# A change to a kernel

A Trainium2 kernel in raw Bass. Each change is traced through the code before it is run; then its result is given, and at the end why.

## The inputs

The reference program's inputs, by name, type and shape:

~~~text
x: float32 [8, 256, 160]
ctx_2048: float32 [8, 512, 256]
L0_xattn_Wq: float32 [160, 160]
L0_xattn_Wk: float32 [160, 256]
L0_xattn_Wv: float32 [160, 256]
L0_xattn_Wk_ip: float32 [160, 256]
L0_xattn_Wv_ip: float32 [160, 256]
L0_xattn_Wo: float32 [160, 160]
L0_xattn_bo: float32 [160]
L1_xattn_a1_wq: float32 [160, 1280]
L1_xattn_a1_wk: float32 [160, 1280]
L1_xattn_a1_wv: float32 [160, 1280]
L1_xattn_a1_wo: float32 [1280, 160]
L1_xattn_a1_bo: float32 [160]
L1_xattn_a2_wq: float32 [160, 1280]
L1_xattn_a2_wk: float32 [256, 1280]
L1_xattn_a2_wv: float32 [256, 1280]
L1_xattn_a2_wo: float32 [1280, 160]
L1_xattn_a2_bo: float32 [160]
L1_xattn_ff_w1: float32 [160, 1280]
L1_xattn_ff_b1: float32 [1280]
L1_xattn_ff_w2: float32 [640, 160]
L1_xattn_ff_b2: float32 [160]
L1_xattn_ln1_g: float32 [160]
L1_xattn_ln1_b: float32 [160]
L1_xattn_ln2_g: float32 [160]
L1_xattn_ln2_b: float32 [160]
L1_xattn_ln3_g: float32 [160]
L1_xattn_ln3_b: float32 [160]
~~~

## The kernel

This version passes the check below. Parts that the changes do not touch are left out, as marked.

~~~python
import numpy as np
import concourse.bass as bass
from concourse import mybir
from contextlib import ExitStack
FP32 = mybir.dt.float32
FP32R = mybir.dt.float32r
BF16 = mybir.dt.bfloat16
ALU = mybir.AluOpType
ACT = mybir.ActivationFunctionType
AX = mybir.AxisListType
B, SQ, C = 8, 256, 160
SK, CC = 512, 256
TEXT = 77
HEADS = 20
D0 = C // HEADS
D1 = 64
INNER = HEADS * D1
FF = 4 * C
P = 128
QT = SQ // P
REST = C - P
EXT = 3 * REST
PAIRS = HEADS // 2
EPS = 1e-5
N_TERMS = [(0, 0, P), (1, 0, P), (0, 1, P), (2, 2, EXT)]
CTX_TERMS = [(0, 0, P), (1, 1, P), (2, 0, P), (3, 1, P), (0, 2, P), (1, 3, P)]
def wait(eng, sem, value):
    if isinstance(value, int) and value <= 0:
        return
    eng.wait_ge(sem, value)
def over_batches(eng, body):
    body(0)
    with eng.Fori(1, B - 1) as b:
        body(b)
    body(B - 1)
def is_last(b):
    return isinstance(b, int) and b == B - 1
def split_weights(nc, sems, staging, pieces):
    loaded, rounded, done = sems
    def load(sp):
        for k, (src, rows, _, _, _) in enumerate(pieces):
            wait(sp, done, k - 1)
            sp.dma_start(staging[0:rows, k % 2, 0:src.shape[1]], src).then_inc(loaded[k % 2], 16)
    def high(act):
        for k, (src, rows, hi, _, _) in enumerate(pieces):
            act.wait_ge(loaded[k % 2], 16 * (k // 2 + 1))
            nc.scalar.activation(hi, staging[0:rows, k % 2, 0:src.shape[1]], ACT.Copy).then_inc(rounded, 1)
    def low(dve):
        for k, (src, rows, hi, lo, lo_rows) in enumerate(pieces):
            r0, r1 = lo_rows
            dve.wait_ge(rounded, k + 1)
            minus = lo if lo_rows != (0, rows) else hi
            nc.vector.tensor_tensor(lo, staging[r0:r1, k % 2, 0:src.shape[1]], minus.bitcast(FP32),
                                    ALU.subtract).then_inc(done, 1)
    return load, high, low
def n_weight_pieces(src_main, src_ext, slots):
    return [(src_main, P, slots[:, 0, :], slots[:, 1, :], (0, P)),
            (src_ext, EXT, slots[0:EXT, 2, :], slots[REST:2 * REST, 2, :], (REST, 2 * REST))]
class LayerNorm:
    def __init__(self, nc, ctx, tag, xs, ident, n_terms, gains, bias_rows, psum):
        sb = lambda name, shape, dt: ctx.enter_context(nc.sbuf_tensor(f"{tag}_{name}", shape, dt))
        sem = lambda name: ctx.enter_context(nc.semaphore(f"{tag}_{name}"))
        self.nc, self.xs, self.ident, self.nt, self.gains, self.rows, self.psum = (
            nc, xs, ident, n_terms, gains, bias_rows, psum)
        self.stats = sb("stats", [P, QT, 6], FP32)
        self.mv = sb("mv", [P, QT, 2], FP32)
# ... lines 67 to 82 left out
    def pool_setup(self, pool):
        self.nc.gpsimd.memset(self.half[:], -0.5).then_inc(self.half_set, 1)
        pool.wait_ge(self.half_set, 1)
    def dve_stats(self, dve, m):
        nc = self.nc
        for qt in range(QT):
            last = nc.vector.bn_stats(self.stats[:, qt], self.xs[:, m, qt])
        last.then_inc(self.stats_chain, 1)
        wait(dve, self.stats_chain, 2 * m + 1)
        nc.vector.memset(self.aggregated[:], 0.0)
        for qt in range(QT):
            last = nc.vector.bn_aggr(self.mv[:, qt], self.stats[:, qt])
        last.then_inc(self.stats_chain, 1)
        wait(dve, self.stats_chain, 2 * m + 2)
        nc.vector.tensor_scalar(self.var[:], self.mv[:, :, 1], EPS, None, ALU.add).then_inc(self.var_ready, 1)
    def pool_rstd(self, pool, m):
        pool.wait_ge(self.var_ready, m + 1)
        self.nc.gpsimd.tensor_tensor(self.rstd[:], self.var[:], self.half[:], ALU.pow).then_inc(self.rstd_ready, 1)
    def dve_xhat(self, dve, m):
        nc = self.nc
        dve.wait_ge(self.rstd_ready, m + 1)
        for qt in range(QT):
            scalars = (self.mv[:, qt, 0:1], self.rstd[:, qt:qt + 1])
            nc.vector.tensor_scalar(self.xhat[:, qt, 0:C], self.xs[:, m, qt], *scalars, ALU.subtract, ALU.mult)
            for r in range(1, 3):
                last = nc.vector.tensor_scalar(self.xhat[:, qt, P + r * REST:P + (r + 1) * REST],
                                               self.xs[:, m, qt, P:C], *scalars, ALU.subtract, ALU.mult)
        last.then_inc(self.xhat_ready, 1)
        dve.wait_ge(self.xhat_ready, m + 1)
        nc.vector.tensor_tensor(self.xs[:, m], self.xs[:, m], self.rows, ALU.add).then_inc(self.biased, 1)
    def pe_transpose(self, pe, m):
        nc = self.nc
        pe.wait_ge(self.xhat_ready, m + 1)
        for qt in range(QT):
            nc.tensor.transpose(self.psum[:, qt * P:(qt + 1) * P], self.xhat[:, qt, 0:P], self.ident)
        for qt in range(QT):
            last = nc.tensor.transpose(self.psum[0:EXT, SQ + qt * P:SQ + (qt + 1) * P],
                                       self.xhat[:, qt, P:P + EXT], self.ident)
        last.then_inc(self.t_ready, 1)
    def dve_n32(self, dve, m):
        nc = self.nc
        dve.wait_ge(self.t_ready, m + 1)
        g, gains = self.gains, nc.vector.tensor_scalar
        gains(self.n32[:, 0], self.psum[:, 0:SQ], g[:, 0:1], g[:, 1:2], ALU.mult, ALU.add)
        gains(self.n32[0:EXT, 1], self.psum[0:EXT, SQ:2 * SQ], g[0:EXT, 2:3], g[0:EXT, 3:4],
              ALU.mult, ALU.add).then_inc(self.n32_ready, 1)
    def act_hi(self, act, m):
        nc = self.nc
        act.wait_ge(self.n32_ready, m + 1)
        nc.scalar.activation(self.nt[:, 0], self.n32[:, 0], ACT.Copy)
        nc.scalar.activation(self.nt[0:EXT, 2], self.n32[0:EXT, 1], ACT.Copy).then_inc(self.n_hi, 1)
    def dve_lo(self, dve, m):
        nc = self.nc
        dve.wait_ge(self.n_hi, m + 1)
        nc.vector.tensor_tensor(self.nt[:, 1], self.n32[:, 0], self.nt[:, 0].bitcast(FP32), ALU.subtract)
        lo = self.nt[2 * REST:EXT, 2]
        nc.vector.tensor_tensor(lo, self.n32[2 * REST:EXT, 1], lo.bitcast(FP32),
                                ALU.subtract).then_inc(self.n_ready, 1)
def attention_layer(nc, tag, xs, ident, dram, ctx_t):
    cross = ctx_t is not None
    NK = SK if cross else SQ
    KT = NK // P
    KB = KT // 2
    NB = 2 * KB
    NS = 2 * QT if cross else 2
    KSLOTS = 4 if cross else 3
    K_TERMS = CTX_TERMS if cross else N_TERMS
    SCALE = float(D1) ** -0.5
    total = PAIRS * B
    with ExitStack() as ctx:
        sb = lambda name, shape, dt: ctx.enter_context(nc.sbuf_tensor(f"{tag}_{name}", shape, dt))
        ps = lambda name, shape: ctx.enter_context(nc.psum_tensor(f"{tag}_{name}", shape, FP32))
        sem = lambda name: ctx.enter_context(nc.semaphore(f"{tag}_{name}"))
        wq = sb("wq", [P, 3, INNER], FP32R)
        wk = sb("wk", [P, KSLOTS, INNER], FP32R)
        wv = sb("wv", [P, KSLOTS, INNER], FP32R)
        wo = sb("wo", [P, PAIRS, C], FP32)
        gains = sb("gains", [P, 4], FP32)
        bo_rows = sb("bo_rows", [P, QT, C], FP32)
        staging = sb("staging", [P, 2, INNER], FP32)
        ones = sb("ones", [P, D1], FP32)
        nt = sb("nt", [P, 3, SQ], FP32R)
        q1 = sb("q1", [P, 2, 2, SQ], FP32R)
        k1 = sb("k1", [P, 2, 2, NK], FP32R)
        q2 = sb("q2", [P, 2, 2, SQ], FP32R)
        k2 = sb("k2", [P, 2, 2, NK], FP32R)
        v = sb("v", [P, KT, INNER], FP32)
        negmax = sb("negmax", [P, 2, QT, 2], FP32)
        probs = sb("probs", [P, 2, 2, KT, SQ], FP32)
        half_sum = sb("half_sum", [P, 2, 2, 2, SQ], FP32)
        key_sum = sb("key_sum", [P, 2, 2, SQ], FP32)
        recip = sb("recip", [P, SQ], FP32)
        ot = sb("ot", [P, 2, SQ], FP32)
        if cross:
            ct32 = sb("ct32", [P, 2, NK], FP32)
            ct = sb("ct", [P, 4, NK], FP32R)
        pa, pb, pv, py = ps("pa", [P, 512]), ps("pb", [P, 512]), ps("pv", [P, 512]), ps("py", [P, 512])
        pscore = ps("pscore", [P, 2, 512])
        pst = ps("pst", [P, 2, 512])
        loaded = [sem("loaded0"), sem("loaded1")]
        rounded, w_done, small_in = sem("rounded"), sem("w_done"), sem("small_in")
        zeroed, ones_set = sem("zeroed"), sem("ones_set")
        ctx_in, c_hi, c_ready = sem("ctx_in"), sem("c_hi"), sem("c_ready")
        q_ready, q_hi, q_split = sem("q_ready"), sem("q_hi"), sem("q_split")
        k_ready, k_hi, k_split = sem("k_ready"), sem("k_hi"), sem("k_split")
        v_ready, v_copied = sem("v_ready"), sem("v_copied")
        score_ready, max_done = sem("score_ready"), sem("max_done")
        max_turned, max_placed, rows_set = sem("max_turned"), sem("max_placed"), sem("rows_set")
        st_ready, exp_done = sem("st_ready"), sem("exp_done")
        half_done, sum_ready = sem("half_done"), sem("sum_ready")
        pv_done, recip_done, ot_ready = sem("pv_done"), sem("recip_done"), sem("ot_ready")
        y_acc, y_taken = sem("y_acc"), sem("y_taken")
        ln = LayerNorm(nc, ctx, f"{tag}_ln", xs, ident, nt, gains, bo_rows[:], pa)
        pieces = n_weight_pieces(dram["wq"], dram["wq_ext"], wq)
        if cross:
            for w, src in ((wk, dram["wk"]), (wv, dram["wv"])):
                for half in range(2):
# ... lines 200 to 204 left out
        def runs(b, t, lag):
            return not isinstance(b, int) or 0 <= PAIRS * b + t - lag < total
        def tail(body):
            for t in range(PAIRS, PAIRS + 4):
                body(B - 1, t)
        own = [slice(h * D1, (h + 1) * D1) for h in range(2)]
        other = [slice((1 - h) * D1, (2 - h) * D1) for h in range(2)]
        extra = [slice((1 - h) * D1, (1 - h) * D1 + 2) for h in range(2)]
        block = ctx.enter_context(nc.Block())
        @block.sync
        def _(sp):
            sp.dma_start(gains[:], dram["gains"]).then_inc(small_in, 16)
            sp.dma_start(bo_rows[:], dram["bo_rows"]).then_inc(small_in, 16)
            sp.dma_start(wo[:], dram["wo"]).then_inc(small_in, 16)
            if cross:
                sp.dma_start(ct32[:], ctx_t[0]).then_inc(ctx_in, 16)
            load_w(sp)
            if cross:
                with sp.Fori(1, B) as b:
                    sp.wait_ge(c_ready, b)
                    sp.dma_start(ct32[:], ctx_t[b]).then_inc(ctx_in, 16)
        @block.tensor
        def _(pe):
            mm = nc.tensor.matmul
            def scores(b, t, which):
                g1, par = PAIRS * b + t - 1, (t - 1) % 2
                for i in which:
                    n = NS * g1 + i
                    wait(pe, max_done, n - 1)
                    if cross:
                        last = mm(pscore[:, i % 2, :], q1[:, par, i // QT, (i % QT) * P:(i % QT + 1) * P],
                                  k1[:, par, i // QT, :], start=True, stop=True)
                    else:
                        for qt in range(QT):
                            last = mm(pscore[:, i % 2, qt * NK:(qt + 1) * NK], q1[:, par, i, qt * P:(qt + 1) * P],
                                      k1[:, par, i, :], start=True, stop=True)
                    last.then_inc(score_ready, 1)
            def values(b, t, kb):
                bank = (pa, pb)[kb]
                acts = ct if cross else nt
                for j in range(2):
                    kt = 2 * kb + j
                    for i, (ws, xs_, rows) in enumerate(K_TERMS):
                        last = mm(bank[:, j * 256:(j + 1) * 256], acts[0:rows, xs_, kt * P:(kt + 1) * P],
                                  wv[0:rows, ws, t * P:t * P + 256], start=i == 0, stop=i == len(K_TERMS) - 1)
                last.then_inc(v_ready, 1)
            def step(b, t):
                g = PAIRS * b + t
                if runs(b, t, 2):
                    g2, par = g - 2, t % 2
                    wait(pe, max_placed, g2 + 1)
                    for h in range(2):
                        for kb in range(KB):
                            n = h * KB + kb
                            wait(pe, exp_done, NB * g2 + n - 1)
                            for j in range(2):
                                out = pst[:, n % 2, j * SQ:(j + 1) * SQ]
                                keys = slice((2 * kb + j) * P, (2 * kb + j + 1) * P)
                                mm(out, k1[:, par, h, keys], q1[:, par, h, :], start=True, stop=False)
                                last = mm(out, k2[:, par, h, keys], q2[:, par, h, :], start=False, stop=True)
                            last.then_inc(st_ready, 1)
                if runs(b, t, 1):
                    wait(pe, q_split, g)
                    wait(pe, k_split, g)
                    wait(pe, max_placed, g - 1)
                    scores(b, t, range(0, NS // 2))
                if runs(b, t, 0):
                    if t == 0:
                        pe.wait_ge(ln.n_ready, b + 1)
                        if cross:
                            pe.wait_ge(c_ready, b + 1)
                    if t % 2:
                        wait(pe, v_copied, KB * (5 * b + t // 2 + 1))
                    elif t == 8 and not is_last(b):
                        pe.wait_ge(ln.n32_ready, b + 2)
                    else:
                        wait(pe, q_split, g)
                    for i, (ws, xs_, rows) in enumerate(N_TERMS):
                        last = mm(pa[:, 0:SQ], wq[0:rows, ws, t * P:(t + 1) * P], nt[0:rows, xs_, :],
                                  start=i == 0, stop=i == len(N_TERMS) - 1)
                    last.then_inc(q_ready, 1)
                    wait(pe, k_split, g)
                    for i, (ws, xs_, rows) in enumerate(K_TERMS):
                        last = mm(pb[:, 0:NK], wk[0:rows, ws, t * P:(t + 1) * P], (ct if cross else nt)[0:rows, xs_, :],
                                  start=i == 0, stop=i == len(K_TERMS) - 1)
                    last.then_inc(k_ready, 1)
                if runs(b, t, 1):
                    scores(b, t, range(NS // 2, NS))
                if runs(b, t, 0) and t % 2 == 0:
                    pe.wait_ge(q_split, g + 1)
                    values(b, t, 0)
                if runs(b, t, 0) and t == 7 and not is_last(b):
                    pe.wait_ge(q_split, g + 1)
                    ln.pe_transpose(pe, b + 1)
                if runs(b, t, 3):
                    g3, par, p = g - 3, (t - 3) % 2, (t - 3) % PAIRS
                    wait(pe, ot_ready, g3)
                    wait(pe, sum_ready, 2 * (g3 + 1))
                    for h in range(2):
                        mm(pv[h * D1:(h + 1) * D1, SQ:2 * SQ], ones[:], key_sum[:, par, h, :], start=True, stop=True)
                    for kt in range(KT):
                        for h in range(2):
                            c0 = p * P + h * D1
                            last = mm(pv[h * D1:(h + 1) * D1, 0:SQ], v[:, kt, c0:c0 + D1], probs[:, par, h, kt, :],
                                      start=kt == 0, stop=kt == KT - 1)
                    last.then_inc(pv_done, 1)
                if runs(b, t, 0) and t % 2 == 0 and cross:
                    pe.wait_ge(k_split, g + 1)
                    values(b, t, 1)
                if runs(b, t, 1):
                    g1, par = g - 1, (t - 1) % 2
                    wait(pe, max_done, NS * (g1 + 1))
                    for qt in range(QT):
                        last = nc.tensor.transpose(pscore[0:2, 0, qt * P:(qt + 1) * P], negmax[:, par, qt, :], ident)
                    last.then_inc(max_turned, 1)
                if runs(b, t, 4):
                    g4, par, p = g - 4, t % 2, (t - 4) % PAIRS
                    if p == 0:
                        wait(pe, y_taken, b)
                    wait(pe, ot_ready, g4 + 1)
                    for qt in range(QT):
                        last = mm(py[:, qt * C:(qt + 1) * C], ot[:, par, qt * P:(qt + 1) * P], wo[:, p, :],
                                  start=p == 0 and qt == 0, stop=p == PAIRS - 1, skip_group_check=True)
                    last.then_inc(y_acc, 1)
            pe.wait_ge(ones_set, 1)
            pe.wait_ge(rows_set, 1)
            pe.wait_ge(small_in, 48)
            ln.pe_transpose(pe, 0)
            pe.wait_ge(w_done, len(pieces))
            over_batches(pe, lambda b: [step(b, t) for t in range(PAIRS)])
            tail(step)
        @block.scalar
        def _(act):
            def hi_ctx(m):
                act.wait_ge(ctx_in, 16 * (m + 1))
                nc.scalar.activation(ct[:, 0:2], ct32[:], ACT.Copy).then_inc(c_hi, 1)
            def step(b, t):
                g = PAIRS * b + t
                if runs(b, t, 2):
                    g2, par = g - 2, t % 2
                    wait(act, pv_done, g2 - 1)
                    for h in range(2):
                        for kb in range(KB):
                            n = h * KB + kb
                            act.wait_ge(st_ready, NB * g2 + n + 1)
                            nc.scalar.activation(probs[:, par, h, 2 * kb:2 * kb + 2, :],
                                                 pst[:, n % 2, :].rearrange("p (k q) -> p k q", k=2),
                                                 ACT.Exp, scale=SCALE).then_inc(exp_done, 1)
                if runs(b, t, 0):
                    par = t % 2
                    act.wait_ge(q_ready, g + 1)
                    for h in range(2):
                        nc.scalar.activation(q1[own[h], par, h, :], pa[own[h], 0:SQ], ACT.Copy)
                        nc.scalar.activation(q1[other[h], par, h, :], pa[own[h], 0:SQ], ACT.Copy).then_inc(q_hi, 1)
                    act.wait_ge(k_ready, g + 1)
                    for h in range(2):
                        nc.scalar.activation(k1[own[h], par, h, :], pb[own[h], 0:NK], ACT.Copy)
                        nc.scalar.activation(k2[own[h], par, h, :], pb[own[h], 0:NK], ACT.Copy).then_inc(k_hi, 1)
                    if t % 2 == 0:
                        for kb in range(KB):
                            act.wait_ge(v_ready, KB * (5 * b + t // 2) + kb + 1)
                            nc.scalar.activation(v[:, 2 * kb:2 * kb + 2, t * P:t * P + 256],
                                                 (pa, pb)[kb][:].rearrange("p (k c) -> p k c", k=2),
                                                 ACT.Copy).then_inc(v_copied, 1)
                    if t == PAIRS - 1 and not is_last(b):
                        ln.act_hi(act, b + 1)
                        if cross:
                            hi_ctx(b + 1)
                if runs(b, t, 1):
                    par = (t - 1) % 2
                    act.wait_ge(max_turned, g)
                    for h in range(2):
                        last = nc.scalar.activation(q2[extra[h], par, h, :], pscore[0:2, 0, 0:SQ], ACT.Copy)
                    last.then_inc(max_placed, 1)
            act.wait_ge(zeroed, 1)
            for par in range(2):
                for h in range(2):
                    last = nc.scalar.activation(k2[extra[h], par, h, :], ident[0:2, h:h + 1].broadcast_to([2, NK]),
                                                ACT.Copy)
            last.then_inc(rows_set, 1)
            high_w(act)
            ln.act_hi(act, 0)
            if cross:
                hi_ctx(0)
            over_batches(act, lambda b: [step(b, t) for t in range(PAIRS)])
            tail(step)
        @block.vector
        def _(dve):
            def lo_ctx(m):
                dve.wait_ge(c_hi, m + 1)
                nc.vector.tensor_tensor(ct[:, 2:4], ct32[:], ct[:, 0:2].bitcast(FP32),
                                        ALU.subtract).then_inc(c_ready, 1)
            def maxima(b, t, which):
                g1, par = PAIRS * b + t - 1, (t - 1) % 2
                for i in which:
                    dve.wait_ge(score_ready, NS * g1 + i + 1)
                    if cross:
                        h, qt = i // QT, i % QT
                        out, src = negmax[:, par, qt, h:h + 1], pscore[:, i % 2, :]
                    else:
                        out, src = negmax[:, par, :, i], pscore[:, i % 2, :].rearrange("p (q k) -> p q k", q=QT)
                    nc.vector.tensor_reduce(out, src, AX.X, ALU.max, negate=True).then_inc(max_done, 1)
            def step(b, t):
                g = PAIRS * b + t
                if runs(b, t, 1):
                    maxima(b, t, range(0, NS // 2))
                if runs(b, t, 0):
                    par = t % 2
                    for h in range(2):
                        dve.wait_ge(q_hi, 2 * g + h + 1)
                        last = nc.vector.tensor_tensor(q2[own[h], par, h, :], pa[own[h], 0:SQ],
                                                       q1[own[h], par, h, :].bitcast(FP32), ALU.subtract)
                    last.then_inc(q_split, 1)
                    for h in range(2):
                        dve.wait_ge(k_hi, 2 * g + h + 1)
                        last = nc.vector.tensor_tensor(k1[other[h], par, h, :], pb[own[h], 0:NK],
                                                       k1[own[h], par, h, :].bitcast(FP32), ALU.subtract)
                    last.then_inc(k_split, 1)
                if runs(b, t, 1):
                    maxima(b, t, range(NS // 2, NS))
                if runs(b, t, 3):
                    g3, par = g - 3, (t - 3) % 2
                    dve.wait_ge(pv_done, g3 + 1)
                    nc.vector.reciprocal(recip[:], pv[:, SQ:2 * SQ]).then_inc(recip_done, 1)
                    dve.wait_ge(recip_done, g3 + 1)
                    wait(dve, y_acc, g3 - 1)
                    nc.vector.tensor_tensor(ot[:, par, :], pv[:, 0:SQ], recip[:], ALU.mult).then_inc(ot_ready, 1)
                if runs(b, t, 4) and t % PAIRS == 3:
                    m = b - 1 if t < PAIRS else b
                    dve.wait_ge(y_acc, g - 3)
                    dve.wait_ge(ln.biased, m + 1)
                    nc.vector.tensor_tensor(xs[:, m], xs[:, m], py[:, 0:QT * C].rearrange("p (q c) -> p q c", q=QT),
                                            ALU.add).then_inc(y_taken, 1)
                if runs(b, t, 0) and not is_last(b):
                    if t == 5:
                        ln.dve_stats(dve, b + 1)
                    if t == 6:
                        ln.dve_xhat(dve, b + 1)
                    if t == 7:
                        ln.dve_n32(dve, b + 1)
                    if t == PAIRS - 1:
                        ln.dve_lo(dve, b + 1)
                        if cross:
                            lo_ctx(b + 1)
            nc.vector.memset(ones[:], 1.0).then_inc(ones_set, 1)
            dve.wait_ge(small_in, 48)
            ln.dve_stats(dve, 0)
            ln.dve_xhat(dve, 0)
            ln.dve_n32(dve, 0)
            low_w(dve)
            ln.dve_lo(dve, 0)
            if cross:
                lo_ctx(0)
            over_batches(dve, lambda b: [step(b, t) for t in range(PAIRS)])
            tail(step)
        @block.gpsimd
        def _(pool):
            def key_sums(b, t, h):
                g2, par = PAIRS * b + t - 2, t % 2
                if h == 0:
                    wait(pool, pv_done, g2 - 1)
                pool.wait_ge(exp_done, NB * g2 + (h + 1) * KB)
                src = probs[:, par, h]
                if cross:
                    nc.gpsimd.tensor_tensor(half_sum[:, par, h], src[:, 0:2], src[:, 2:4], ALU.add).then_inc(half_done, 1)
                    wait(pool, half_done, 2 * g2 + h + 1)
                    src = half_sum[:, par, h]
                nc.gpsimd.tensor_tensor(key_sum[:, par, h], src[:, 0], src[:, 1], ALU.add).then_inc(sum_ready, 1)
            def step(b, t):
                for h in range(2):
                    if runs(b, t, 2):
                        key_sums(b, t, h)
                if runs(b, t, 0) and t == 5 and not is_last(b):
                    ln.pool_rstd(pool, b + 1)
            nc.gpsimd.memset(q2[:].bitcast(FP32), 0.0)
            nc.gpsimd.memset(k2[:].bitcast(FP32), 0.0).then_inc(zeroed, 1)
            ln.pool_setup(pool)
            ln.pool_rstd(pool, 0)
            over_batches(pool, lambda b: [step(b, t) for t in range(PAIRS)])
            tail(step)
GROUP = 4
GROUPS = HEADS // GROUP
ROWS = P // GROUP
def narrow_attention_layer(nc, tag, xs, ident, dram, x_t, ctx_t):
    KT = SK // P
    NB = GROUP * KT // 2
    NS = GROUP * QT
    STEPS = 2 * GROUPS
    TURNS = B // 2
    SCALE = float(D0) ** -0.5
    total = GROUPS * B
    WIDE = GROUPS * P
    with ExitStack() as ctx:
        sb = lambda name, shape, dt: ctx.enter_context(nc.sbuf_tensor(f"{tag}_{name}", shape, dt))
        ps = lambda name, shape: ctx.enter_context(nc.psum_tensor(f"{tag}_{name}", shape, FP32))
        sem = lambda name: ctx.enter_context(nc.semaphore(f"{tag}_{name}"))
# ... lines 501 to 524 left out
        v = sb("v", [P, 2, KT, HEADS, ROWS], FP32)
        negmax = sb("negmax", [P, 2, GROUP, 2, QT], FP32)
        diag = sb("diag", [P, 2, GROUP, 2, SQ], BF16)
        probs = sb("probs", [P, 2, GROUP, KT, SQ], FP32)
# ... lines 529 to 531 left out
        pa, pb, pv, pd = ps("pa", [P, 512]), ps("pb", [P, 512]), ps("pv", [P, 512]), ps("pd", [P, 512])
        pscore = ps("pscore", [P, 2, 512])
        pst = ps("pst", [P, 2, 512])
        loaded = [sem("loaded0"), sem("loaded1")]
        rounded, w_done, small_in = sem("rounded"), sem("w_done"), sem("small_in")
# ... lines 537 to 540 left out
        v_ready, v_copied = sem("v_ready"), sem("v_copied")
        score_ready, max_done, diag_ready = sem("score_ready"), sem("max_done"), sem("diag_ready")
        st_ready, exp_done = sem("st_ready"), sem("exp_done")
        pv_done, sums_copied, den_ready = sem("pv_done"), sem("sums_copied"), sem("den_ready")
        recip_done, ot_ready = sem("recip_done"), sem("ot_ready")
# ... lines 546 to 551 left out
        def runs(a, t, lag):
            return not isinstance(a, int) or 0 <= STEPS * a + t - lag < total
        def turns(eng, step, lags):
            for t in range(STEPS):
                step(0, t)
            with eng.Fori(1, TURNS - 1) as a:
                for t in range(STEPS):
                    step(a, t)
            for t in range(STEPS + lags):
                step(TURNS - 1, t)
        def next_batch(a, t):
            if t % GROUPS != GROUPS - 1 or (isinstance(a, int) and STEPS * a + t >= total - 1):
                return None
            return 2 * a + t // GROUPS + 1
        block = ctx.enter_context(nc.Block())
        @block.sync
        def _(sp):
            for place, name in ((marks, "marks"), (part32, "part"), (pick, "pick"), (wo, "wo"), (bo_rows, "bo_rows")):
                sp.dma_start(place[:], dram[name]).then_inc(small_in, 16)
            sp.dma_start(x32[:], x_t[0]).then_inc(x_in, 16)
            sp.dma_start(ct32[:], ctx_t[0]).then_inc(ctx_in, 16)
            load_w(sp)
            with sp.Fori(1, B) as b:
                sp.wait_ge(in_ready, b)
                sp.dma_start(x32[:], x_t[b]).then_inc(x_in, 16)
                sp.dma_start(ct32[:], ctx_t[b]).then_inc(ctx_in, 16)
        @block.tensor
        def _(pe):
            mm = nc.tensor.matmul
            def scores(a, t, which):
                g1, par = STEPS * a + t - 1, (t - 1) % 2
                for i in which:
                    wait(pe, max_done, NS * g1 + i - 1)
                    j, qt = i // QT, i % QT
                    mm(pscore[:, i % 2, :], qm[:, par, j, qt * P:(qt + 1) * P], k4[:, par, :],
                       start=True, stop=True).then_inc(score_ready, 1)
            def project(out, w, rows_cols, acts, terms):
                for i, (ws, xs_, rows) in enumerate(terms):
                    last = mm(out, w[0:rows, ws, rows_cols], acts(xs_, rows), start=i == 0, stop=i == len(terms) - 1)
                return last
            def step(a, t):
                g = STEPS * a + t
                u = t % GROUPS
                if runs(a, t, 2):
                    g2, par = g - 2, t % 2
                    wait(pe, diag_ready, GROUP * (g2 + 1))
                    for j in range(GROUP):
                        for kb in range(KT // 2):
                            n = j * (KT // 2) + kb
                            wait(pe, exp_done, NB * g2 + n - 1)
                            for i in range(2):
                                kt = 2 * kb + i
                                out = pst[:, n % 2, i * SQ:(i + 1) * SQ]
                                if kt == 0:
                                    mm(out, part[:, 0, :], diag[:, par, j, 0, :], start=True, stop=False)
                                mm(out, part[:, 1, :] if kt == 0 else ones_b[:], diag[:, par, j, 1, :],
                                   start=kt > 0, stop=False)
                                last = mm(out, k4[:, par, kt * P:(kt + 1) * P], qm[:, par, j, :], start=False, stop=True)
                            last.then_inc(st_ready, 1)
                if runs(a, t, 1):
                    wait(pe, qm_ready, g)
                    wait(pe, k4_ready, g)
                    scores(a, t, range(0, 3))
                if runs(a, t, 0):
                    b = 2 * a + t // GROUPS
# ... lines 617 to 620 left out
                    else:
                        wait(pe, q4_done, g)
                        wait(pe, k4_ready, g)
                    cols = slice(u * P, (u + 1) * P)
                    project(pa[:, 0:SQ], wq, cols, lambda s, r: nt[0:r, s, :], N_TERMS)
                    project(pa[:, SQ:2 * SQ], wk, cols, lambda s, r: ct[0:r, s, 0:SQ], CTX_TERMS)
                    project(pb[:], wk_ip, cols, lambda s, r: ct[0:r, s, :], CTX_TERMS).then_inc(qk_ready, 1)
                if runs(a, t, 1):
                    scores(a, t, range(3, 6))
                if runs(a, t, 3):
                    g3, par, u3 = g - 3, (t - 3) % 2, (t - 3) % GROUPS
# ... lines 632 to 634 left out
                    wait(pe, sums_copied, g3)
                    wait(pe, exp_done, NB * (g3 + 1))
                    for kt in range(KT):
                        for j in range(GROUP):
                            last = mm(pv[j * ROWS:(j + 1) * ROWS, 0:SQ], v[:, vb, kt, GROUP * u3 + j, :],
                                      probs[:, par, j, kt, :], start=kt == 0, stop=kt == KT - 1)
                    last.then_inc(pv_done, 1)
                if runs(a, t, 1):
                    scores(a, t, range(6, NS))
                if runs(a, t, 5) and (t - 5) % GROUPS == GROUPS - 1:
                    wait(pe, ot_ready, g - 4)
                    for qt in range(QT):
                        for u5 in range(GROUPS):
                            last = mm(pd[:, qt * C:(qt + 1) * C], ot[:, u5, qt * P:(qt + 1) * P], wo[:, u5, :],
                                      start=u5 == 0, stop=u5 == GROUPS - 1)
                    last.then_inc(y_ready, 1)
                if runs(a, t, 4):
# ... lines 652 to 656 left out
                    wait(pe, sums_copied, g4 + 1)
                    mm(pd[:, 0:SQ], pick[:], sums[:, par, :], start=True, stop=True).then_inc(den_ready, 1)
                if runs(a, t, 0) and u == 2:
                    b = 2 * a + t // GROUPS
                    pe.wait_ge(q4_done, g + 1)
                    pe.wait_ge(k4_ready, g + 1)
                    for kt in range(KT):
                        if kt >= 2:
                            pe.wait_ge(v_copied, KT * b + kt - 1)
                        for i, (ws, xs_, rows) in enumerate(CTX_TERMS):
                            last = mm((pa, pb)[kt % 2][:, 0:2 * C], ct[0:rows, xs_, kt * P:(kt + 1) * P],
                                      wv[0:rows, ws, :], start=i == 0, stop=i == len(CTX_TERMS) - 1)
                        last.then_inc(v_ready, 1)
# ... lines 670 to 674 left out
        def _(act):
            def hi_inputs(m):
                act.wait_ge(x_in, 16 * (m + 1))
                nc.scalar.activation(nt[:, 0], x32[:, 0], ACT.Copy)
                nc.scalar.activation(nt[0:EXT, 2], x32[0:EXT, 1], ACT.Copy)
                act.wait_ge(ctx_in, 16 * (m + 1))
                nc.scalar.activation(ct[:, 0:2], ct32[:], ACT.Copy).then_inc(in_hi, 1)
            def step(a, t):
                g = STEPS * a + t
                u = t % GROUPS
                if runs(a, t, 2):
                    g2, par = g - 2, t % 2
                    wait(act, pv_done, g2 - 1)
                    for j in range(GROUP):
                        for kb in range(KT // 2):
                            n = j * (KT // 2) + kb
                            act.wait_ge(st_ready, NB * g2 + n + 1)
                            nc.scalar.activation(probs[:, par, j, 2 * kb:2 * kb + 2, :],
                                                 pst[:, n % 2, :].rearrange("p (k q) -> p k q", k=2),
                                                 ACT.Exp, scale=SCALE).then_inc(exp_done, 1)
                if runs(a, t, 0):
                    par = t % 2
                    act.wait_ge(qk_ready, g + 1)
                    nc.scalar.activation(q_signed[:], pa[:, 0:SQ], ACT.Copy, scale=q_sign)
                    nc.scalar.activation(k_signed[:, 0:TEXT], pa[:, SQ:SQ + TEXT], ACT.Copy,
                                         scale=k_sign).then_inc(a_rounded, 1)
                    nc.scalar.activation(k_signed[:, TEXT:SK], pb[:, TEXT:SK], ACT.Copy,
                                         scale=k_sign).then_inc(b_rounded, 1)
                    act.wait_ge(q4_done, g + 1)
                    for j in range(GROUP):
                        last = nc.scalar.activation(qm[:, par, j, :], q4[:], ACT.Copy, scale=head_mask[j])
                    last.then_inc(qm_ready, 1)
                if runs(a, t, 3):
                    g3, par = g - 3, (t - 3) % 2
                    act.wait_ge(pv_done, g3 + 1)
                    wait(act, ot_ready, g3 - 1)
                    nc.scalar.activation(sums[:, par, :], pv[:, 0:SQ], ACT.Copy).then_inc(sums_copied, 1)
                if runs(a, t, 0) and u == 2:
                    b, vb = 2 * a + t // GROUPS, t // GROUPS
                    for kt in range(KT):
                        act.wait_ge(v_ready, KT * b + kt + 1)
                        src = (pa, pb)[kt % 2]
                        heads = lambda i: src[:, i * C:(i + 1) * C].rearrange("p (h d) -> p h d", d=D0)
                        ip = v[:, vb, kt, :, D0:2 * D0]
                        if kt == 0:
                            nc.scalar.activation(v[:, vb, 0, :, 0:D0], heads(0), ACT.Copy, scale=is_text)
                            last = nc.scalar.activation(ip, heads(1), ACT.Copy, scale=is_ip)
                        else:
                            last = nc.scalar.activation(ip, heads(1), ACT.Copy)
                        last.then_inc(v_copied, 1)
                if (m := next_batch(a, t)) is not None:
                    hi_inputs(m)
            act.wait_ge(small_in, 80)
# ... lines 728 to 732 left out
        def _(dve):
            def lo_inputs(m):
                dve.wait_ge(in_hi, m + 1)
                minus = lambda out, x, hi: nc.vector.tensor_tensor(out, x, hi.bitcast(FP32), ALU.subtract)
                minus(nt[:, 1], x32[:, 0], nt[:, 0])
                minus(nt[2 * REST:EXT, 2], x32[2 * REST:EXT, 1], nt[2 * REST:EXT, 2])
                minus(ct[:, 2:4], ct32[:], ct[:, 0:2]).then_inc(in_ready, 1)
            def maxima(a, t, which):
                g1, par = STEPS * a + t - 1, (t - 1) % 2
                for i in which:
                    dve.wait_ge(score_ready, NS * g1 + i + 1)
                    j, qt = i // QT, i % QT
                    for s, keys in enumerate((slice(0, TEXT), slice(TEXT, SK))):
                        last = nc.vector.tensor_reduce(negmax[:, par, j, s, qt:qt + 1], pscore[:, i % 2, keys],
                                                       AX.X, ALU.max, negate=True)
                    last.then_inc(max_done, 1)
            def step(a, t):
                g = STEPS * a + t
                if runs(a, t, 1):
                    maxima(a, t, range(0, 3))
                if runs(a, t, 0):
                    par = t % 2
                    fuse = nc.vector.scalar_tensor_tensor
                    dve.wait_ge(a_rounded, g + 1)
                    fuse(out=q4[:], in0=pa[:, 0:SQ], scalar=q_lo, in1=q_signed[:].bitcast(FP32),
                         op0=ALU.mult, op1=ALU.add)
                    fuse(out=k4[:, par, 0:TEXT], in0=pa[:, SQ:SQ + TEXT], scalar=k_lo,
                         in1=k_signed[:, 0:TEXT].bitcast(FP32), op0=ALU.mult, op1=ALU.add).then_inc(q4_done, 1)
                    dve.wait_ge(b_rounded, g + 1)
                    fuse(out=k4[:, par, TEXT:SK], in0=pb[:, TEXT:SK], scalar=k_lo,
                         in1=k_signed[:, TEXT:SK].bitcast(FP32), op0=ALU.mult, op1=ALU.add).then_inc(k4_ready, 1)
                if runs(a, t, 1):
                    maxima(a, t, range(3, NS))
                if runs(a, t, 5) and (t - 5) % GROUPS == GROUPS - 1:
                    m = 2 * a + (t - 5) // GROUPS
                    nc.vector.tensor_tensor(xs[:, m], xs[:, m], bo_rows[:], ALU.add).then_inc(biased, 1)
                    dve.wait_ge(biased, m + 1)
                    dve.wait_ge(y_ready, m + 1)
                    nc.vector.tensor_tensor(xs[:, m], xs[:, m], pd[:, 0:QT * C].rearrange("p (q c) -> p q c", q=QT),
                                            ALU.add).then_inc(y_taken, 1)
                if runs(a, t, 4):
                    g4, par, u4 = g - 4, t % 2, (t - 4) % GROUPS
                    dve.wait_ge(den_ready, g4 + 1)
                    nc.vector.reciprocal(recip[:], pd[:, 0:SQ]).then_inc(recip_done, 1)
                    dve.wait_ge(recip_done, g4 + 1)
                    nc.vector.tensor_tensor(ot[:, u4, :], sums[:, par, :], recip[:], ALU.mult).then_inc(ot_ready, 1)
                if next_batch(a, t) is not None:
                    lo_inputs(next_batch(a, t))
            nc.vector.memset(ones_b[:], 1.0)
# ... lines 782 to 795 left out
        def _(pool):
            def step(a, t):
                if runs(a, t, 1):
                    g1, par = STEPS * a + t - 1, (t - 1) % 2
                    wait(pool, exp_done, NB * (g1 - 1))
                    for j in range(GROUP):
                        pool.wait_ge(max_done, NS * g1 + QT * (j + 1))
                        nc.gpsimd.tensor_tensor(diag[:, par, j].rearrange("p s (q c) -> p (s q) c", q=QT),
                                                ident.unsqueeze(1).broadcast_to([P, 2 * QT, P]),
                                                negmax[:, par, j].rearrange("p s q -> p (s q)").unsqueeze(2)
                                                .broadcast_to([P, 2 * QT, P]), ALU.mult).then_inc(diag_ready, 1)
            nc.gpsimd.memset(v[:], 0.0).then_inc(v_cleared, 1)
            turns(pool, step, 6)
def feed_forward_layer(nc, tag, xs, ident, dram, out):
    FT = FF // P
    with ExitStack() as ctx:
        sb = lambda name, shape, dt: ctx.enter_context(nc.sbuf_tensor(f"{tag}_{name}", shape, dt))
        ps = lambda name, shape: ctx.enter_context(nc.psum_tensor(f"{tag}_{name}", shape, FP32))
        sem = lambda name: ctx.enter_context(nc.semaphore(f"{tag}_{name}"))
# ... lines 815 to 824 left out
        pt, py = ps("pt", [P, 512]), ps("py", [P, 512])
# ... lines 826 to 829 left out
        ln = LayerNorm(nc, ctx, f"{tag}_ln", xs, ident, nt, gains, b2_rows[:], pt)
# ... lines 831 to 834 left out
        def _(sp):
            for place, name in ((gains, "gains"), (b2_rows, "b2_rows"), (b1, "b1"), (w2, "w2")):
                sp.dma_start(place[:], dram[name]).then_inc(small_in, 16)
            load_w(sp)
            with sp.Fori(0, B) as b:
                sp.wait_ge(y_taken, b + 1)
                sp.dma_start(out[b], xs[:, b]).then_inc(stored, 16)
            sp.wait_ge(stored, 16 * B)
# ... lines 843 to 869 left out
        def _(act):
            def batch(b):
                for i in range(FT):
                    act.wait_ge(h_ready, FT * b + i + 1)
                    nc.scalar.activation(gate[:, i, :], ph[:, i, SQ:2 * SQ], ACT.Gelu,
                                         bias=b1[:, FT + i:FT + i + 1]).then_inc(gelu_done, 1)
                if not is_last(b):
                    ln.act_hi(act, b + 1)
            high_w(act)
            act.wait_ge(small_in, 64)
            ln.act_hi(act, 0)
            over_batches(act, batch)
# ... lines 882 to 907 left out
        def _(pool):
            ln.pool_setup(pool)
            ln.pool_rstd(pool, 0)
            with pool.Fori(1, B) as b:
                ln.pool_rstd(pool, b)
def build(nc, t, out):
    with ExitStack() as ctx:
        xs = ctx.enter_context(nc.sbuf_tensor("xs", [P, B, QT, C], FP32))
        ident = ctx.enter_context(nc.sbuf_tensor("identity", [P, P], FP32))
        inputs_in = ctx.enter_context(nc.semaphore("inputs_in"))
        with nc.Block() as block:
            @block.sync
            def _(sp):
                sp.dma_start(ident[:], t["ident"]).then_inc(inputs_in, 16)
                with sp.Fori(0, B) as b:
                    sp.dma_start(xs[:, b], t["x"][b]).then_inc(inputs_in, 16)
                sp.wait_ge(inputs_in, 16 * (B + 1))
# ... lines 925 to 967 left out
    def gains(n):
        g, b = inputs[f"L1_xattn_{n}_g"], inputs[f"L1_xattn_{n}_b"]
        out = np.zeros((P, 4), np.float32)
        out[:, 0], out[:, 1] = g[:P], b[:P]
        out[:EXT, 2], out[:EXT, 3] = np.concatenate([g[P:]] * 3), np.concatenate([b[P:]] * 3)
        return out
# ... lines 974 to 989 left out
def kernel(**inputs):
# ... lines 991 to 996 left out
    for key in laid_out(inputs):
        name = f"in_{key.replace('.', '_')}"
        a = arrays[name]
        ap = nc.dram_tensor(name, a.shape, mybir.dt.from_np(a.dtype), kind="ExternalInput").ap()
# ... lines 1001 to 1005 left out
    out = nc.dram_tensor("out", (B, P, QT, C), FP32, kind="ExternalOutput").ap()
# ... lines 1007 to 1010 left out
~~~

## The check

Each version is built for the chip and then run in the instruction-level simulator with its race detector on. The run must end, and the outputs must be finite and agree with the reference within bounds. A version can fail by a data race, a semaphore race, a deadlock, NaN or inf, wrong values, a read of memory that it has not written, or a refusal by the build. The simulator fills memory that was never written with NaN and refuses most reads of bytes that still belong to an earlier tile. The race detector takes semaphore waits and drains, with what follows from them, as order. Queue order serves between TensorE's matmuls and transposes, except in the row-tile case below; on another engine it does not order a compute instruction's write after an earlier compute instruction's read, whatever the distance. It also counts as data races, when nothing orders them, two engines on one PSUM bank and 32-partition quadrant, reads included; two matmuls from different row tiles of one tiling mode into one bank and quadrant; and two Pool instructions in which different Q7 cores both read or both write the same 16 partitions, the cores being counted from each operand's start partition. A wait on an engine's compute instruction covers its earlier compute instructions. Most reads of SBUF or PSUM bytes last written under another tensor's name are refused, padding included.

## Change 1, to the kernel above

~~~diff
--- before.py
+++ after.py
@@ -248,26 +248,27 @@
                         last = mm(bank[:, j * 256:(j + 1) * 256], acts[0:rows, xs_, kt * P:(kt + 1) * P],
                                   wv[0:rows, ws, t * P:t * P + 256], start=i == 0, stop=i == len(K_TERMS) - 1)
                 last.then_inc(v_ready, 1)
+            def turned_scores(b, t, n):
+                g2, par, h, kb = PAIRS * b + t - 2, t % 2, n // KB, n % KB
+                wait(pe, exp_done, NB * g2 + n - 1)
+                for j in range(2):
+                    out = pst[:, n % 2, j * SQ:(j + 1) * SQ]
+                    keys = slice((2 * kb + j) * P, (2 * kb + j + 1) * P)
+                    mm(out, k1[:, par, h, keys], q1[:, par, h, :], start=True, stop=False)
+                    last = mm(out, k2[:, par, h, keys], q2[:, par, h, :], start=False, stop=True)
+                last.then_inc(st_ready, 1)
             def step(b, t):
                 g = PAIRS * b + t
                 if runs(b, t, 2):
-                    g2, par = g - 2, t % 2
-                    wait(pe, max_placed, g2 + 1)
-                    for h in range(2):
-                        for kb in range(KB):
-                            n = h * KB + kb
-                            wait(pe, exp_done, NB * g2 + n - 1)
-                            for j in range(2):
-                                out = pst[:, n % 2, j * SQ:(j + 1) * SQ]
-                                keys = slice((2 * kb + j) * P, (2 * kb + j + 1) * P)
-                                mm(out, k1[:, par, h, keys], q1[:, par, h, :], start=True, stop=False)
-                                last = mm(out, k2[:, par, h, keys], q2[:, par, h, :], start=False, stop=True)
-                            last.then_inc(st_ready, 1)
-                if runs(b, t, 1):
-                    wait(pe, q_split, g)
-                    wait(pe, k_split, g)
                     wait(pe, max_placed, g - 1)
-                    scores(b, t, range(0, NS // 2))
+                for n in range(NB):
+                    if runs(b, t, 2):
+                        turned_scores(b, t, n)
+                    if n == 0 and runs(b, t, 1):
+                        wait(pe, q_split, g)
+                        wait(pe, k_split, g)
+                    if runs(b, t, 1):
+                        scores(b, t, range(n, n + 1))
                 if runs(b, t, 0):
                     if t == 0:
                         pe.wait_ge(ln.n_ready, b + 1)
@@ -289,13 +290,11 @@
                                   start=i == 0, stop=i == len(K_TERMS) - 1)
                     last.then_inc(k_ready, 1)
                 if runs(b, t, 1):
-                    scores(b, t, range(NS // 2, NS))
-                if runs(b, t, 0) and t % 2 == 0:
-                    pe.wait_ge(q_split, g + 1)
-                    values(b, t, 0)
-                if runs(b, t, 0) and t == 7 and not is_last(b):
-                    pe.wait_ge(q_split, g + 1)
-                    ln.pe_transpose(pe, b + 1)
+                    g1, par = g - 1, (t - 1) % 2
+                    wait(pe, max_done, NS * (g1 + 1))
+                    for qt in range(QT):
+                        last = nc.tensor.transpose(pscore[0:2, 0, qt * P:(qt + 1) * P], negmax[:, par, qt, :], ident)
+                    last.then_inc(max_turned, 1)
                 if runs(b, t, 3):
                     g3, par, p = g - 3, (t - 3) % 2, (t - 3) % PAIRS
                     wait(pe, ot_ready, g3)
@@ -308,15 +307,15 @@
                             last = mm(pv[h * D1:(h + 1) * D1, 0:SQ], v[:, kt, c0:c0 + D1], probs[:, par, h, kt, :],
                                       start=kt == 0, stop=kt == KT - 1)
                     last.then_inc(pv_done, 1)
-                if runs(b, t, 0) and t % 2 == 0 and cross:
-                    pe.wait_ge(k_split, g + 1)
-                    values(b, t, 1)
-                if runs(b, t, 1):
-                    g1, par = g - 1, (t - 1) % 2
-                    wait(pe, max_done, NS * (g1 + 1))
-                    for qt in range(QT):
-                        last = nc.tensor.transpose(pscore[0:2, 0, qt * P:(qt + 1) * P], negmax[:, par, qt, :], ident)
-                    last.then_inc(max_turned, 1)
+                if runs(b, t, 0) and t % 2 == 0:
+                    pe.wait_ge(q_split, g + 1)
+                    values(b, t, 0)
+                    if cross:
+                        pe.wait_ge(k_split, g + 1)
+                        values(b, t, 1)
+                if runs(b, t, 0) and t == 7 and not is_last(b):
+                    pe.wait_ge(q_split, g + 1)
+                    ln.pe_transpose(pe, b + 1)
                 if runs(b, t, 4):
                     g4, par, p = g - 4, t % 2, (t - 4) % PAIRS
                     if p == 0:
@@ -356,6 +355,13 @@
                     for h in range(2):
                         nc.scalar.activation(q1[own[h], par, h, :], pa[own[h], 0:SQ], ACT.Copy)
                         nc.scalar.activation(q1[other[h], par, h, :], pa[own[h], 0:SQ], ACT.Copy).then_inc(q_hi, 1)
+                if runs(b, t, 1):
+                    par = (t - 1) % 2
+                    act.wait_ge(max_turned, g)
+                    for h in range(2):
+                        last = nc.scalar.activation(q2[extra[h], par, h, :], pscore[0:2, 0, 0:SQ], ACT.Copy)
+                    last.then_inc(max_placed, 1)
+                if runs(b, t, 0):
                     act.wait_ge(k_ready, g + 1)
                     for h in range(2):
                         nc.scalar.activation(k1[own[h], par, h, :], pb[own[h], 0:NK], ACT.Copy)
@@ -370,12 +376,6 @@
                         ln.act_hi(act, b + 1)
                         if cross:
                             hi_ctx(b + 1)
-                if runs(b, t, 1):
-                    par = (t - 1) % 2
-                    act.wait_ge(max_turned, g)
-                    for h in range(2):
-                        last = nc.scalar.activation(q2[extra[h], par, h, :], pscore[0:2, 0, 0:SQ], ACT.Copy)
-                    last.then_inc(max_placed, 1)
             act.wait_ge(zeroed, 1)
             for par in range(2):
                 for h in range(2):
@@ -407,7 +407,7 @@
             def step(b, t):
                 g = PAIRS * b + t
                 if runs(b, t, 1):
-                    maxima(b, t, range(0, NS // 2))
+                    maxima(b, t, range(NS))
                 if runs(b, t, 0):
                     par = t % 2
                     for h in range(2):
@@ -420,8 +420,6 @@
                         last = nc.vector.tensor_tensor(k1[other[h], par, h, :], pb[own[h], 0:NK],
                                                        k1[own[h], par, h, :].bitcast(FP32), ALU.subtract)
                     last.then_inc(k_split, 1)
-                if runs(b, t, 1):
-                    maxima(b, t, range(NS // 2, NS))
                 if runs(b, t, 3):
                     g3, par = g - 3, (t - 3) % 2
                     dve.wait_ge(pv_done, g3 + 1)
~~~

### Trace

1. The diff, hunk by hunk.
- Hunk 1 (PE): the `pst` matmuls move into `turned_scores`. `wait(pe, max_placed, g - 1)` now stands only under `runs(b, t, 2)`. A loop over `n in range(NB)` interleaves `turned_scores` with one `scores` each. Touches `pst`, `pscore`, `exp_done`, `st_ready`, `q_split`, `k_split`, `max_done`, `score_ready`.
- Hunk 2 (PE): the second half of `scores` goes. The `negmax` transposes into `pscore[0:2, 0]` (`max_turned`) move up behind the k projection.
- Hunk 3 (PE): `values(b, t, 0)` and `ln.pe_transpose` move behind the `pv` block, where `values(b, t, 1)` already stood. Touches `pa`, `pb`, `q_split`, `k_split`, `v_ready`.
- Hunks 4 and 5 (ACT): the `q2[extra[h]]` copies from `pscore` move between the q copies and the k copies. The k block loses its own `par = t % 2`.
- Hunks 6 and 7 (DVE): all `NS` maxima come first in a step.

2. Does the `NB` loop cover all scores? Self attention: NK=256, KT=2, KB=1, NB=2, NS=2. Cross attention: NK=512, KT=4, KB=2, NB=4, NS=4. NB equals NS in both, so the `score_ready` and `max_done` counts per step are unchanged.

3. Is the `max_placed` wait the same? The old first wait was `g2 + 1 = g - 1`, the same value. The old second wait was under `runs(b, t, 1)`; the two guards differ only at g=1, where the value is 0, and at g=81, where no scores run but the lag-2 guard holds. Nothing is lost. It still orders ACT's read of `pscore` bank 0 from step g-1 before the first score of step g.

4. Can the new order deadlock? PE in step g: `turned_scores` n waits `exp_done >= NB*g2+n-1`, which ACT gives once `st_ready` for n-2 arrives. `scores` i waits `max_done >= NS*g1+i-1`, and DVE now does all maxima before it waits on `q_hi`. At g=5, cross: the scores wait for `max_done` 15, 16, 17, 18, and the transposes for 20, which DVE reaches after score 3. ACT runs exps, q copies (`q_ready`), placing (`max_turned`), k copies (`k_ready`), v copies (`v_ready`). PE raises these as `q_ready`, `k_ready`, `max_turned`, then `v_ready`, and needs only `q_split` and `k_split` before `values`. ACT supplies `q_hi` and `k_hi` before its `v_ready` wait. The `pv` block needs `ot_ready >= g3` from DVE's previous step and `sum_ready` from Pool's previous step. No cycle appears.

5. Are `pa` and `pb` still protected? `values(b, t, 0)` keeps `q_split >= g + 1`, which follows both q copies and the DVE subtractions from `pa`. `values(b, t, 1)` keeps `k_split >= g + 1`. `ln.pe_transpose` at t=7 keeps `q_split >= g + 1`. The odd-step projection keeps its `v_copied` wait. These waits moved with their blocks.

6. Which `par` do the k copies use? The changed ACT step reads:
- `if runs(b, t, 0): par = t % 2` and the q copies;
- `if runs(b, t, 1): par = (t - 1) % 2` and the placing;
- `if runs(b, t, 0):` with `k1[own[h], par, h, :]` and `k2[own[h], par, h, :]`, and no new assignment.

At g=0, `runs(0, 0, 1)` is false, so `par` is 0, as before. At g=1 it becomes (1-1)%2 = 0, where the original used 1. At g=2 it is 1 instead of 0. Inside `Fori`, `runs` is always true, so every step is flipped. At g=79 it is 0 instead of 1. From g=1 on, ACT writes the keys of pair g into the slot that belongs to pair g-1.

7. Who still uses the intended slot? DVE keeps `par = t % 2`. At g=1 it waits `k_hi >= 3` and runs `tensor_tensor(k1[other[0], 1, 0, :], pb[own[0], 0:NK], k1[own[0], 1, 0, :].bitcast(FP32), ALU.subtract)`. The writers of `k1` are the ACT copies (rows `own[h]`) and this subtraction (rows `other[h]`). Pool clears only `q2` and `k2`. ACT wrote slot 0 at g=0 and slot 0 again at g=1, so `k1[0:64, 1, 0, :]` has had no writer under this name. This read of unwritten SBUF is certain on every schedule.

8. Does a race come earlier, at ACT's misplaced write in step 1? That write hits `k1[own[h], 0, h]` and `k2[own[h], 0, h]`. Earlier readers:
- PE's scores of step 1 read `k1[:, 0]` (par (1-1)%2 = 0). ACT waits `k_ready >= 2` and `max_turned >= 1`, both raised by later PE instructions, and a wait on an engine's compute instruction covers its earlier compute instructions.
- DVE's subtraction of step 0 read `k1[own[h], 0]`. PE waited `k_split >= 1` before raising `k_ready` to 2, which carries the order to ACT.
- ACT's own write at g=0 is ordered through `k_hi`, `k_split`, `k_ready`.
- The setup write to `k2[extra[h]]` covers other partitions.

The write is ordered on all sides, so no race precedes step 7's read.

9. What follows that read? PE's step 2 waits `max_placed >= 1` and runs `turned_scores` n=0 for pair 0, reading `k1[:, 0, 0]` and `k2[:, 0, 0]`. ACT raised `max_placed` to 1 just before its misplaced k copies into those same bytes. PE waits `k_split >= 2` only after `turned_scores` n=0 (`if n == 0 and runs(b, t, 1)`), and the `exp_done` wait is -1 and skipped. So PE's read of `k1[0:64, 0, 0]` and ACT's write of `k1[own[0], 0, 0]` at g=1 have no order between them. This corrects the close of step 8: it covered only earlier readers, and this later reader is unordered.

10. Which comes first in time? After `max_placed` reaches 1, ACT starts the `k1` copy for h=0 at once, since `k_ready` is already 2. PE at the end of step 1 has nothing left: t is odd so no `values`, and the lag-3 and lag-4 guards are false. It stands at `max_placed >= 1` and issues `mm(out, k1[:, 0, 0, keys], q1[:, 0, 0, :])` as soon as the count arrives. The matmul and ACT's `k1` copy thus start together. DVE's read needs `k_hi >= 3`, raised only after both the `k1` and `k2` copies for h=0 have completed. The conflicting pair on `k1` is therefore complete about one ACT copy before DVE may read the unwritten bytes.

11. Remaining places. The placing writes `q2[extra[h], (t-1)%2]` with the right `par`; its earlier PE readers are covered by `max_turned >= g`. Its `pscore` bank 0 read follows the transposes, which follow all maxima through `max_done`. The v copies use no `par`. No buffer, shape or operand kind is new, so the build has nothing new to refuse.

12. Weighing. One fault, the stale `par`, yields two certain failures in the first `attention_layer`. The unordered pair of ACT's write to `k1[own[0], 0, 0]` and PE's read in `turned_scores` is missing an order on every schedule, and PE's read is released by the `max_placed` increment that ACT makes just before its write. The unwritten read of `k1[own[0], 1, 0]` needs two finished ACT copies first. The forecast is a data race, with the unwritten read as second candidate should PE's matmul be delayed past DVE's subtraction.

Verdict before the run: it fails with a data race (chance of passing: 2 in 100).

### Result

The version failed with a data race.

~~~text
RaceCondition: Single-core race (core 0)
READ(a1_k1) without proper synchronization with prior op WRITE(a1_k1) which is Activation instruction #740, but this READ is only synchronized with Activation instructions through #739.
Prior Instruction I-8214 : ACT Activation wait:S[a1_k_ready]>=2 out=[dt.float32r@a1_k1_set:[[1024, 64], [1, 256]]] in=[dt.float32@a1_pb_set:[[512, 64], [1, 256]], 0, 1, 0] func=ActivationFunctionType.Copy 
Current Instruction I-6679 :  PE Matmult wait:S[a1_max_placed]>=1 out=[dt.float32@a1_pst_set:[[1024, 128], [1, 256]]] in=[dt.float32r@a1_q1_set:[[1024, 128], [1, 256]], dt.float32r@a1_k1_set:[[1024, 128], [1, 128]]] start_tensor_calc=True stop_tensor_calc=False tile_size=(128, 128) tile_position=(0, 0) 
~~~

## Trying a fix

Steps 6 and 9 found this: the prior ACT copy, waiting `a1_k_ready` >= 2, and the current PE matmul, waiting `a1_max_placed` >= 1, meet in `a1_k1`. The repair must restore `par = t % 2` for the k copies; other reordered blocks set their own `par`.

~~~diff
--- before.py
+++ after.py
@@ -363,4 +363,5 @@
                     last.then_inc(max_placed, 1)
                 if runs(b, t, 0):
+                    par = t % 2
                     act.wait_ge(k_ready, g + 1)
                     for h in range(2):
~~~

The k copies of pair g return to slot `t % 2`. Its earlier readers on PE, the `scores` and the `turned_scores` of pair g - 2, precede `k_ready` g + 1, and DVE again subtracts from written rows. No count or space total changes. The remaining risk is a second fault in the reordering that the early stop hid; the `max_placed`, `max_done`, `q_split`, `k_split` and `v_copied` waits, recounted, still cover their buffers, so a pass is likely. Chance of passing: 92 in 100.

The patched version passed the check.

The pass confirms that the k copies again write slot `t % 2`, clear of PE's pending reads; the patched version was not run on a chip. The patch cures the fault, adds no wait and gives up no part of the change. The printed code shows no other place to mend. The reordered hunks passed together; no run tested one of them alone.

## Why change 1 failed

A wait on `max_placed` covers ACT's earlier instructions and none that follow the increment. The Trainium skill, Trainium Architecture — The Big Picture, says engines synchronize only through semaphores. Before the change the k copies stood ahead of the placing and wrote slot `t % 2`. By the code a chip would be harmed too (not run): pair 1's keys overwrite pair 0's.

The trace in hindsight. Step 6 found the stale `par`, and step 9 named the exact pair. Step 3 holds: the two guards differ only at g=1 and g=81, and no wait is lost. Step 8 closed falsely with "no race precedes step 7's read", as step 9 corrected. The first result settles the doubt of steps 10 and 12: the race was reported before the unwritten read. The patched version's pass bears out steps 4 and 5 for the order kept.

To carry over. When a block that assigns a parity or slot variable is moved into the middle of an engine's step, check which value every later line of that step now indexes with, and compare it with the slot that the other engines read and write for the same trip.
